# A change to a kernel

A Trainium2 kernel in raw Bass for eight cores. Each change is traced through the code before it is run; then its result is given, and at the end why.

## The inputs

From the reference program:

~~~python
kernel_name = 'mk_macaron_d1_jaxref_1024_02a5f0'
def setup_inputs(seed: int = 0):
    np.random.seed(seed)
    _w = jnp.asarray
    def _L0_attn_setup():
        import jax, jax.numpy as jnp
        import numpy as np
        D_MODEL = 1024
        N_HEADS = 16
        HEAD_DIM = D_MODEL // N_HEADS
        key = jax.random.key(seed)
        ks = jax.random.split(key, 9)
        B, T = (2, 2048)
        s = 1.0 / np.sqrt(D_MODEL)
        x = jax.random.normal(ks[0], (B, T, D_MODEL), dtype=jnp.float32)
        Wq = jax.random.uniform(ks[1], (D_MODEL, D_MODEL), jnp.float32, -s, s)
        bq = jax.random.uniform(ks[2], (D_MODEL,), jnp.float32, -s, s)
        Wk = jax.random.uniform(ks[3], (D_MODEL, D_MODEL), jnp.float32, -s, s)
        bk = jax.random.uniform(ks[4], (D_MODEL,), jnp.float32, -s, s)
        Wv = jax.random.uniform(ks[5], (D_MODEL, D_MODEL), jnp.float32, -s, s)
        bv = jax.random.uniform(ks[6], (D_MODEL,), jnp.float32, -s, s)
        Wp = jax.random.uniform(ks[7], (D_MODEL, D_MODEL), jnp.float32, -s, s)
        bp = jax.random.uniform(ks[8], (D_MODEL,), jnp.float32, -s, s)
        return {'x': x, 'Wq': Wq, 'bq': bq, 'Wk': Wk, 'bk': bk, 'Wv': Wv, 'bv': bv, 'Wp': Wp, 'bp': bp}
    _L0_attn_in = _L0_attn_setup()
    def _L0_ffn_setup():
        import jax, jax.numpy as jnp
        import numpy as np
        E = 8
        K = 2
        D = 1024
        B, N = (4, 4096)
        DC = 512
        key = jax.random.key(seed)
        ks = jax.random.split(key, 6)
        x = jax.random.normal(ks[0], (B, N, D), jnp.float32)
        cond = jax.random.normal(ks[1], (B, N, DC), jnp.float32)
        mask = jnp.ones((B, N), jnp.float32)
        W_shared = jax.random.normal(ks[2], (D, D), jnp.float32) * 0.02
        W_expert = jax.random.normal(ks[3], (D, D), jnp.float32) * 0.02
        W_gate = jax.random.normal(ks[4], (D, E - 1), jnp.float32) * 0.02
        bias = jnp.zeros((D,), jnp.float32)
        return dict(x=x, cond=cond, mask=mask, W_shared=W_shared, W_expert=W_expert, W_gate=W_gate, bias=bias)
    _L0_ffn_in = _L0_ffn_setup()
    _d = {
        "L0_attn_x": _L0_attn_in["x"],
        "L0_attn_Wq": _L0_attn_in["Wq"],
        "L0_attn_bq": _L0_attn_in["bq"],
        "L0_attn_Wk": _L0_attn_in["Wk"],
        "L0_attn_bk": _L0_attn_in["bk"],
        "L0_attn_Wv": _L0_attn_in["Wv"],
        "L0_attn_bv": _L0_attn_in["bv"],
        "L0_attn_Wp": _L0_attn_in["Wp"],
        "L0_attn_bp": _L0_attn_in["bp"],
        "L0_ffn_cond": _L0_ffn_in["cond"],
        "L0_ffn_mask": _L0_ffn_in["mask"],
        "L0_ffn_W_shared": _L0_ffn_in["W_shared"],
        "L0_ffn_W_expert": _L0_ffn_in["W_expert"],
        "L0_ffn_W_gate": _L0_ffn_in["W_gate"],
        "L0_ffn_bias": _L0_ffn_in["bias"],
    }
    _x0 = _d["L0_attn_x"]
    _d["L0_attn_x"] = jax.random.normal(jax.random.fold_in(jax.random.key(seed), 1), (16, 2048, 1024), dtype=_x0.dtype)
    del _x0
    return _d
~~~

## The kernel

This version passes the check below. Parts that the changes do not touch are left out, as marked.

~~~python
import contextlib
import numpy as np
import concourse.bass as bass
import concourse.mybir as mybir
from concourse.bass_utils import run_bass_kernel_spmd
F32 = mybir.dt.float32
BF16 = mybir.dt.bfloat16
AF = mybir.ActivationFunctionType
ALU = mybir.AluOpType
AX = mybir.AxisListType
D = 1024
SEQ = 2048
NSEQ = 2
NCHUNK = 8
NTILE = 32
DCN = 8
HPN = 8
EPS = 1e-5
SCALE = 0.125
BOUND = -0.55 * SCALE
NXA = 6
NXC = 8
NXN = 4
NQK = 4
NST = 6
QUADS = [(i // 4, i % 4, hp, j, i * HPN + hp) for i in range(NCHUNK) for hp in range(HPN)
         for j in range(0, 4 * (i % 4) + 4, 2)]
NQUAD = len(QUADS)
NUNIT = NCHUNK * HPN
START = [0] * (NUNIT + 1)
DIAG = [0] * (NQUAD + 1)
# ... lines 32 to 34 left out
LAG = 2
RING = 10240
LOC, PRED = [], []
# ... lines 38 to 47 left out
def is_end(k):
    return 0 <= k < NQUAD and k + 1 == START[QUADS[k][4] + 1]
def is_diag(k):
    return 0 <= k < NQUAD and DIAG[k + 1] > DIAG[k]
def k_off(c, j):
    return max(0, j - 4 * c) * 128
def ffn_order(l, i):
    out = []
    for t in range(4):
        for h in range(2):
            out.append(("f", l, 4 * i + t, h))
        if t:
            out.append(("sx", l, 4 * i + t - 1))
    out.append(("sx", l, 4 * i + 3))
    return out
def qkv_order(i):
    return ([("q", i, hp) for hp in range(HPN)] + [("k", i, hp) for hp in range(HPN)]
            + [("v", 4 * i + t, h) for t in range(4) for h in range(2)])
def a_order():
    o = []
    o += [("ld", n) for n in range(4)]
    o += [("wl", j) for j in range(NST)]
    o += [("st", n) for n in range(4)] + [("r", 0, 0)] + [("a", 0, n) for n in range(4)]
    for n in range(4):
        o.append(("t", 0, n))
    for dc in range(DCN):
        o += [("ws", dc), ("wl", 2 * dc + NST), ("wl", 2 * dc + 1 + NST)]
        if dc == 4:
            o += [("ld", 4), ("ld", 5)]
    o += [("ga", 0, 0), ("gb", 0, 0)] + ffn_order(0, 0)
    o += [("r", 1, 0)]
    for n in range(4):
        o += [("a", 1, n), ("t", 1, n)]
    o += [("ld", 6), ("ld", 7)]
    o += [("st", n) for n in range(4, 8)] + [("r", 0, 1)]
    for n in range(4, 8):
        o += [("a", 0, n), ("t", 0, n)]
    o += [("ga", 0, 1), ("gb", 0, 1)]
    cast = list(range(16, 48))
    for e in ffn_order(0, 1):
        o.append(e)
        if e[0] == "f":
            j = cast.pop(0)
            o += [("wc", j), ("wl", j + NST)]
    for i in range(NCHUNK):
        aux = {k: [] for k in range(24)}
        if i < 7:
            aux[1].append(("r", 1, i + 1))
            for t in range(4):
                aux[2 + t].append(("a", 1, 4 * i + 4 + t))
                aux[6 + t].append(("t", 1, 4 * i + 4 + t))
        if i < 6:
            for t in range(4):
                aux[4 + t].append(("ld", 4 * i + 8 + t))
                aux[8 + t].append(("st", 4 * i + 8 + t))
                aux[13 + t].append(("a", 0, 4 * i + 8 + t))
                aux[16 + t].append(("t", 0, 4 * i + 8 + t))
            aux[12].append(("r", 0, i + 2))
            aux[20].append(("ga", 0, i + 2))
            aux[22].append(("gb", 0, i + 2))
        for k, e in enumerate(qkv_order(i)):
            o.append(e)
            if cast:
                j = cast.pop(0)
                o += [("wc", j), ("wl", j + NST)]
            o += aux[k]
            if k == 9:
                o.append(("n", 0, i))
            if k == 17:
                o.append(("n", 1, i))
            if k == 19:
                o.append(("b1", i))
            if k == 21:
                o.append(("b2", i))
        if i < 6:
            o += ffn_order(0, i + 2)
    return o
def c_order():
    o = []
    for i in range(NCHUNK):
        before, after = [], []
        if i == 0:
            o += [("xl", t) for t in range(4)]
        if i:
            f = ffn_order(1, i - 1)
            half = len(f) // 2 if i == 7 else 0
            before, after = f[:half], f[half:]
            if i == 7:
                before = [("ga", 1, 6), ("gb", 1, 6)] + before
        if i in (0, 7):
            o += [("ol", i)]
        o += before
        for t in range(4):
            for h in range(2):
                o.append(("p", 4 * i + t, h))
                if 0 < i < 7 and t + h == 1:
                    o.append(("gb" if t else "ga", 1, i - 1))
        if i < 6:
            o += [("ol", i + 1)]
        rest = [("r", 2, i)] + [("a", 2, 4 * i + t) for t in range(4)]
        for e in after:
            o.append(e)
            if e[0] == "f" and rest:
                o.append(rest.pop(0))
        o += rest + [("t", 2, 4 * i + t) for t in range(4)]
        if i < 7:
            o += [("xl", 4 * i + 4 + t) for t in range(4)]
    return o + [("ga", 1, 7), ("gb", 1, 7)] + ffn_order(1, 7)
HEAVY = ("q", "k", "v", "f", "p")
def make_order():
    other = a_order() + c_order()
    out = []
    state = {"k": 0, "avail": 0, "acc": 0.0, "al": 0, "before": 0}
    def loads():
        u = state["al"]
        while u < NUNIT and START[u + 1] <= state["avail"] and START[PRED[u] + 1] <= max(0, state["k"] - LAG):
            out.append(("al", u))
            u += 1
        state["al"] = u
    def step():
        k = state["k"]
        state["k"] += 1
        out.append(("qd", k))
        v = k - LAG
        if is_end(v):
            out.append(("oe", QUADS[v][4]))
        if is_diag(k - 1):
            out.append(("mk", k - 1))
        loads()
        return [("bc", QUADS[v][4])] if is_end(v) else []
    heavy = [e[0] in HEAVY for e in other]
    first = other.index(("v", 3, 1))
    end = len(other) - 1
    left = 24
    while left:
        left -= heavy[end]
        end -= 1
    total = sum(heavy[first + 1:end + 1])
    p = hold = 0
    late = []
    def flush():
        nonlocal late
        out.extend(late)
        late = [("os", e[1]) for e in late if e[0] == "bc"]
    for n, e in enumerate(other):
        if e[0] == "ol":
            while ("os", HPN * e[1] + HPN - 1) not in out:
                if not late:
                    late = step()
                flush()
        out.append(e)
        if e[0] in HEAVY:
            flush()
        if e[0] == "v" and e[1] % 4 == 3 and e[2] == 1:
            state["avail"] = START[HPN * (e[1] // 4) + HPN]
            loads()
            hold, state["before"] = 3, START[HPN * (e[1] // 4)]
        if n > first and heavy[n]:
            p += 1
            hold -= 1
            todo = NQUAD - state["k"]
            rate = todo / max(1, total - p + 1)
            state["acc"] = min(state["acc"] + rate, 2.0)
            while state["acc"] >= 1 and state["k"] < state["avail"] and (
                    hold <= 0 or state["k"] < state["before"]):
                state["acc"] -= 1
                late += step()
    return out
ORDER = make_order()
SHARED = {}
for _e in ORDER:
    if _e[0] in ("t", "ga", "f", "q", "k", "v", "n", "b2", "bc", "p"):
        _m = len(SHARED)
        SHARED[_e] = (_m % 2, _m // 2)
XNUSE = {}
for _e in ORDER:
    if _e[0] == "a":
        XNUSE[_e] = len(XNUSE)
XNENTRY = {v: k for k, v in XNUSE.items()}
def qk_n(i, hp, is_k):
    return 16 * i + 8 * is_k + hp
def build_program():
    nc = bass.Bass("TRN2", target_bir_lowering=False)
    x_in = nc.dram_tensor("x", [NSEQ * SEQ, D], F32, kind="ExternalInput").ap()
    out = nc.dram_tensor("out", [NSEQ * SEQ, D], F32, kind="ExternalOutput").ap()
    wts = nc.dram_tensor("wts", [D, D], F32, kind="ExternalInput").ap()
    wte = nc.dram_tensor("wte", [D, D], F32, kind="ExternalInput").ap()
    wtq = nc.dram_tensor("wtq", [D, D], F32, kind="ExternalInput").ap()
    wtk = nc.dram_tensor("wtk", [D, D], F32, kind="ExternalInput").ap()
    wtv = nc.dram_tensor("wtv", [D, D], F32, kind="ExternalInput").ap()
    wtp = nc.dram_tensor("wtp", [D, D], F32, kind="ExternalInput").ap()
    wg = nc.dram_tensor("wg", [D, 7], F32, kind="ExternalInput").ap()
    b_q = nc.dram_tensor("b_q", [1, D], F32, kind="ExternalInput").ap()
    b_k = nc.dram_tensor("b_k", [1, D], F32, kind="ExternalInput").ap()
    b_v = nc.dram_tensor("b_v", [1, D], F32, kind="ExternalInput").ap()
    b_p = nc.dram_tensor("b_p", [1, D], F32, kind="ExternalInput").ap()
    b_f = nc.dram_tensor("b_f", [1, D], F32, kind="ExternalInput").ap()
    x1d = nc.dram_tensor("x1d", [NTILE, 128, D], F32, kind="Internal").ap()
    qd = nc.dram_tensor("qd", [NSEQ, HPN, 128, SEQ], BF16, kind="Internal").ap()
    kd = nc.dram_tensor("kd", [NSEQ, HPN, 128, SEQ], BF16, kind="Internal").ap()
    vd = nc.dram_tensor("vd", [NSEQ, HPN, 128, 16, 128], BF16, kind="Internal").ap()
    od = nc.dram_tensor("od", [NCHUNK, HPN, 128, 512], BF16, kind="Internal").ap()
    with contextlib.ExitStack() as st:
        def sb(name, shape, dt):
            return st.enter_context(nc.sbuf_tensor(name, shape, dt))
        def sem(name):
            return st.enter_context(nc.semaphore(name))
        WF = sb("WF", [128, DCN, D], BF16)
        WP = sb("WP", [128, DCN, D], BF16)
        WQKV = sb("WQKV", [128, 3, DCN, D], BF16)
        WGT = sb("WGT", [128, DCN, 7], BF16)
        WGS = sb("WGS", [128, DCN, 7], F32)
        BQ = sb("BQ", [128, DCN], F32)
        BK = sb("BK", [128, DCN], F32)
        BV = sb("BV", [128, D], BF16)
        BP = sb("BP", [128, D], BF16)
        BF = sb("BF", [128, D], BF16)
        TRI = sb("TRI", [128, 128], BF16)
        IDE = sb("IDE", [128, 128], BF16)
        ONES = sb("ONES", [128, 128], BF16)
        SEL = sb("SEL", [128, 2, 128], BF16)
        BD = sb("BD", [128, 2, 32], BF16)
        ATT = sb("ATT", [128, NST * 2 * D], BF16)
        PT = sb("PT", [128, 2, 4, 512], BF16)
        OS = sb("OS", [128, 2, 512], F32)
        DSB = sb("DSB", [128, 2, 512], BF16)
        LNR = sb("LNR", [128, 512], F32)
        RR = sb("RR", [128, 2, 512], F32)
        OTT = sb("OTT", [128, 2, 512], BF16)
        XC = sb("XC", [128, NXA, D], F32)
        XN = sb("XN", [128, NXN, D], BF16)
        XT1 = sb("XT1", [128, DCN, 512], BF16)
        XT2 = sb("XT2", [128, 2, DCN, 512], BF16)
        QKS = sb("QKS", [128, NQK, 512], BF16)
        SQ = sb("SQ", [128, 8, 512], BF16)
        VST = sb("VST", [128, 2, D], BF16)
        BNS = sb("BNS", [128, 2, 12], F32)
        MV = sb("MV", [128, 3, 2, 4, 2], F32)
        LV = sb("LV", [128, 3, 4], F32)
        RS = sb("RS", [128, 3, 2, 4], F32)
        GM = sb("GM", [128, 4], F32)
        GD = sb("GD", [128, 4, 8], F32)
        GE = sb("GE", [128, 4, 8], F32)
        G8 = sb("G8", [128, 4, 8], F32)
        GT = sb("GT", [128, 4], F32)
        GR = sb("GR", [128, 4], F32)
        GW = sb("GW", [128, 4, 2], F32)
        GG = sb("GG", [128, 4], F32)
        NQN = sb("NQN", [128, 2, NCHUNK], F32)
        NM = sb("NM", [128, 1], F32)
        NV = sb("NV", [128, 1], F32)
        DG = sb("DG", [128, 128], BF16)
        MB = sb("MB", [128, NCHUNK, 4, 2], F32)
        PS = st.enter_context(nc.psum_tensor("PS", [128, 8, 512], F32))
        S_BANK, O_BANK, D_BANK, SH_BANK = 0, 4, 5, 6
        OTC = WQKV[:, 0, :, :].rearrange("p c (b f) -> p b c f", b=2)
        XCC = WQKV[:, 1:3, :, :].bitcast(F32).rearrange("p a c f -> p (a c) f").rearrange(
            "p (n m) f -> p n (m f)", n=NXC)
        STG = ATT[:, :].bitcast(F32).rearrange("p (n f) -> p n f", n=NST)
        BST = XT2[:, :, :, :].bitcast(F32).rearrange("p a c f -> p (a c f)").rearrange("p (n f) -> p n f", n=4)
        def xtile(l, n):
            return XC[:, n % NXA, :] if l < 2 else XCC[:, n % NXC, :]
        def qtile(u):
            return ATT[:, LOC[u][0]:LOC[u][0] + 512]
        def ktile(u):
            return ATT[:, LOC[u][0] + 512:(LOC[u][0] + LOC[u][1] + 512) // 2]
        def vtile(u):
            return ATT[:, (LOC[u][0] + LOC[u][1] + 512) // 2:LOC[u][1]]
        def ptile(k):
            if k % 3 < 2:
                return PT[:, k % 3, :, :]
            return ATT[:, RING:RING + 2048].rearrange("p (a f) -> p a f", a=4)
        def sbank(e):
            return PS[:, SH_BANK + SHARED[e][0], :]
        g_c = sem("g_const")
        d_b = sem("d_bias")
        v_c = sem("v_const")
        d_wl = [sem("d_wl%d" % i) for i in range(NST)]
        d_xa = [sem("d_xa%d" % i) for i in range(NXA)]
        d_x1 = [sem("d_x1%d" % i) for i in range(NXA)]
        d_xc = [sem("d_xc%d" % i) for i in range(NXC)]
        d_o = [sem("d_o%d" % i) for i in range(NXC)]
        d_qk = [sem("d_qk%d" % i) for i in range(NQK)]
        d_v = [sem("d_v%d" % i) for i in range(2)]
# ... lines 332 to 339 left out
        v_ws = sem("v_wsum")
        v_s = [sem("v_stats%d" % l) for l in range(3)]
        v_a = [sem("v_apply%d" % l) for l in range(3)]
# ... lines 343 to 345 left out
        a_ch = sem("a_chain")
        a_wc = sem("a_wcast")
        a_r = [sem("a_rstd%d" % l) for l in range(3)]
# ... lines 349 to 353 left out
        g_ot = sem("g_ot")
        def filled(e, entry):
            b, m = SHARED[entry]
            e.wait_ge(p_sh[b], m + 1)
        def read_out(e, entry):
            b, m = SHARED[entry]
            e.wait_ge(r_sh[b], m + 1)
        def was_filled(instr, entry):
            instr.then_inc(p_sh[SHARED[entry][0]], 1)
        def was_read(instr, entry):
            instr.then_inc(r_sh[SHARED[entry][0]], 1)
        def gpsimd_program(e):
            n = 0
            def const(instr):
                nonlocal n
                instr.then_inc(g_c, 1)
                n += 1
                e.wait_ge(g_c, n)
# ... lines 372 to 390 left out
            for en in ORDER:
                if en[0] == "a" and en[1] != 1:
                    l, m = en[1], en[2]
                    e.wait_ge(v_c, V_CONST)
                    e.wait_ge(v_a[l], m + 1)
                    x = xtile(l, m)
                    e.tensor_tensor(x, x, BF[:, :], ALU.add).then_inc(g_b[l], 1)
                elif en[0] == "xl":
                    m = en[1]
                    e.wait_ge(d_xc[m % NXC], 16 * (m // NXC + 1))
                    x = xtile(2, m)
                    e.tensor_tensor(x, x, BP[:, :], ALU.add).then_inc(g_b[1], 1)
                elif en[0] in ("q", "k"):
                    m = qk_n(en[1], en[2], en[0] == "k")
# ... lines 405 to 417 left out
        G_CONST = 16
        V_CONST = 3
        def sync_program(e):
            with nc.allow_non_contiguous_dma(reason="small constants"):
                e.dma_start(out=BQ[:, :], in_=b_q.rearrange("o (c p) -> p (o c)", p=128)).then_inc(d_b, 16)
                e.dma_start(out=BK[:, :], in_=b_k.rearrange("o (c p) -> p (o c)", p=128)).then_inc(d_b, 16)
                e.dma_start(out=WGS[:, :, :], in_=wg.rearrange("(c p) g -> p c g", p=128)).then_inc(d_b, 16)
            e.dma_start(out=BST[:, 0, :], in_=b_v.broadcast_to([128, D])).then_inc(d_b, 16)
            e.dma_start(out=BST[:, 1, :], in_=b_p.broadcast_to([128, D])).then_inc(d_b, 16)
            e.dma_start(out=BST[:, 2, :], in_=b_f.broadcast_to([128, D])).then_inc(d_b, 16)
            for en in ORDER:
                if en[0] == "wl" and en[1] < 48:
                    j = en[1]
                    if j < 16:
                        src, dc = (wts, wte)[j % 2], j // 2
                    else:
                        src, dc = (wtq, wtk, wtv, wtp)[(j - 16) // 8], j % 8
                    if j >= NST:
                        if j - NST < 16:
                            e.wait_ge(v_ws, (j - NST) // 2 + 1)
                        else:
                            e.wait_ge(a_wc, j - NST - 15)
                    e.dma_start(out=STG[:, j % NST, :],
                                in_=src[dc * 128:(dc + 1) * 128, :]).then_inc(d_wl[j % NST], 16)
                elif en[0] == "ld":
                    m = en[1]
                    if m >= NXA:
                        e.wait_ge(d_x1[m % NXA], 16 * (m // NXA))
                        e.wait_ge(v_a[1], m - NXA + 1)
                    e.dma_start(out=XC[:, m % NXA, :],
                                in_=x_in[m * 128:(m + 1) * 128, :]).then_inc(d_xa[m % NXA], 16)
                elif en[0] == "sx":
# ... lines 450 to 452 left out
                    if l == 0:
                        e.dma_start(out=x1d[m], in_=XC[:, m % NXA, :]).then_inc(d_x1[m % NXA], 16)
                    else:
                        e.dma_start(out=out[m * 128:(m + 1) * 128, :],
                                    in_=XCC[:, m % NXC, :]).then_inc(d_o[m % NXC], 16)
                elif en[0] in ("q", "k"):
                    i, hp = en[1], en[2]
                    m = qk_n(i, hp, en[0] == "k")
                    dst = qd if en[0] == "q" else kd
                    read_out(e, en)
                    e.dma_start(out=dst[i // 4, hp, :, (i % 4) * 512:(i % 4 + 1) * 512],
# ... lines 464 to 470 left out
                elif en[0] == "al":
# ... lines 472 to 484 left out
                    w = (c + 1) * 512
                    e.dma_start(out=qtile(u), in_=qd[s, hp, :, c * 512:w]).then_inc(d_al[u % 4], 16)
                    e.dma_start(out=ktile(u), in_=kd[s, hp, :, 0:w]).then_inc(d_al[u % 4], 16)
                    e.dma_start(out=vtile(u).rearrange("p (j f) -> p j f", f=128),
                                in_=vd[s, hp, :, 0:4 * c + 4, :]).then_inc(d_al[u % 4], 16)
                elif en[0] == "os":
                    u = en[1]
                    e.wait_ge(g_ot, u + 1)
                    e.dma_start(out=od[u // HPN, u % HPN], in_=OTT[:, u % 2, :]).then_inc(d_os[u % 2], 16)
                elif en[0] == "ol":
# ... lines 495 to 498 left out
                    filled(e, ("v", NTILE - 1, 1))
                    if i >= 2:
                        filled(e, ("p", 4 * (i - 2) + 3, 1))
                    e.dma_start(out=OTC[:, i % 2, :, :],
                                in_=od[i].rearrange("h p f -> p h f")).then_inc(d_ol[i % 2], 16)
                elif en[0] == "xl":
                    m = en[1]
                    filled(e, ("v", NTILE - 1, 1))
                    e.wait_ge(d_x1[m % NXA], 16 * (m // NXA + 1))
                    if m >= NXC:
                        e.wait_ge(d_o[m % NXC], 16 * (m // NXC))
                    e.dma_start(out=XCC[:, m % NXC, :], in_=x1d[m]).then_inc(d_xc[m % NXC], 16)
            for b in range(NXC):
                e.wait_ge(d_o[b], 16 * (NTILE // NXC))
        def tensor_program(e):
            e.wait_ge(g_c, G_CONST)
            e.wait_ge(v_c, V_CONST)
            def bank_free(en):
                b, m = SHARED[en]
                if m:
                    e.wait_ge(r_sh[b], m)
# ... lines 520 to 559 left out
            for en in ORDER:
# ... lines 561 to 567 left out
                elif kind == "t":
                    l, n = en[1], en[2]
                    r = XNUSE[("a", l, n)] % NXN
                    bank_free(en)
                    e.wait_ge(v_a[l], n + 1)
                    pv = sbank(en).bitcast(BF16)
                    for dc in range(DCN):
# ... lines 575 to 588 left out
                elif kind == "f":
                    l, n, h = en[1], en[2], en[3]
                    i, t = divmod(n, 4)
                    x = XT1 if l == 0 else XT2[:, i % 2, :, :]
                    if l == 0 and n == 0 and h == 0:
                        e.wait_ge(v_ws, DCN)
                    bank_free(en)
                    for dc in range(DCN):
                        m = e.matmul(sbank(en), x[:, dc, t * 128:(t + 1) * 128],
                                     WF[:, dc, h * 512:(h + 1) * 512], start=(dc == 0), stop=(dc == DCN - 1))
                    was_filled(m, en)
                elif kind in ("q", "k"):
                    i, hp = en[1], en[2]
                    w = kind == "k"
                    if i == 0 and hp == 0:
                        e.wait_ge(a_wc, 16 if w else 8)
                    bank_free(en)
                    if hp == 0:
# ... lines 607 to 642 left out
                elif kind == "p":
                    n, h = en[1], en[2]
                    i, t = divmod(n, 4)
                    if t == 0 and h == 0:
                        e.wait_ge(d_ol[i % 2], 16 * (i // 2 + 1))
                    if n == 0 and h == 0:
                        e.wait_ge(a_wc, 32)
                    bank_free(en)
                    for hp in range(HPN):
                        m = e.matmul(sbank(en), OTC[:, i % 2, hp, t * 128:(t + 1) * 128],
                                     WP[:, hp, h * 512:(h + 1) * 512], start=(hp == 0), stop=(hp == HPN - 1))
                    was_filled(m, en)
        def vector_program(e):
            nch = 0
            def step(instr):
                nonlocal nch
                instr.then_inc(v_ch, 1)
                nch += 1
                e.wait_ge(v_ch, nch)
            def stats(l, n):
                i, t = divmod(n, 4)
                x = xtile(l, n)
                e.bn_stats(BNS[:, n % 2, 0:6], x[:, 0:512])
                step(e.bn_stats(BNS[:, n % 2, 6:12], x[:, 512:1024]))
                e.bn_aggr(MV[:, l, i % 2, t, :], BNS[:, n % 2, :]).then_inc(v_s[l], 1)
            e.wait_ge(d_b, 16 * 6)
            e.tensor_copy(BV[:, :], BST[:, 0, :])
            e.tensor_copy(BP[:, :], BST[:, 1, :])
            e.tensor_scalar_mul(BF[:, :], BST[:, 2, :], 0.5).then_inc(v_c, 1)
            e.tensor_copy(WGT[:, :, :], WGS[:, :, :]).then_inc(v_c, 1)
            e.memset(PS[:, D_BANK, :], 0.0).then_inc(v_c, 1)
            for en in ORDER:
                kind = en[0]
                if kind == "st":
                    n = en[1]
                    e.wait_ge(d_xa[n % NXA], 16 * (n // NXA + 1))
                    stats(0, n)
                elif kind == "ws":
                    dc = en[1]
                    for j in (2 * dc, 2 * dc + 1):
                        e.wait_ge(d_wl[j % NST], 16 * (j // NST + 1))
                    e.tensor_tensor(WF[:, dc, :], STG[:, (2 * dc) % NST, :], STG[:, (2 * dc + 1) % NST, :],
                                    ALU.add).then_inc(v_ws, 1)
                elif kind == "a":
                    l, n = en[1], en[2]
                    i, t = divmod(n, 4)
                    r = XNUSE[en]
                    e.wait_ge(a_r[l], i + 1)
                    if r >= NXN:
                        filled(e, ("t",) + XNENTRY[r - NXN][1:])
                    e.tensor_scalar(XN[:, r % NXN, :], xtile(l, n), MV[:, l, i % 2, t, 0:1],
                                    RS[:, l, i % 2, t:t + 1], ALU.subtract, ALU.mult).then_inc(v_a[l], 1)
                elif kind == "t":
                    l, n = en[1], en[2]
# ... lines 697 to 781 left out
                elif kind == "oe":
# ... lines 783 to 787 left out
                    e.tensor_copy(OS[:, u % 2, :], PS[:, O_BANK, :])
                    e.tensor_copy(DSB[:, u % 2, :], PS[:, D_BANK, :]).then_inc(v_oe, 1)
                elif kind == "p":
                    n, h = en[1], en[2]
# ... lines 792 to 798 left out
        def scalar_program(e):
            nch = 0
            for en in ORDER:
                kind = en[0]
                if kind == "wc":
                    j = en[1]
                    w, dc = divmod(j - 16, 8)
                    dst = WP[:, dc, :] if w == 3 else WQKV[:, w, dc, :]
                    e.wait_ge(d_wl[j % NST], 16 * (j // NST + 1))
                    e.copy(dst, STG[:, j % NST, :]).then_inc(a_wc, 1)
                elif kind == "r":
                    l, i = en[1], en[2]
                    e.wait_ge(v_s[l], 4 * i + 4)
                    e.activation(LV[:, l, :], MV[:, l, i % 2, :, 1:2].rearrange("p t o -> p (t o)"),
                                 AF.Ln, bias=EPSC).then_inc(a_ch, 1)
                    nch += 1
                    e.wait_ge(a_ch, nch)
                    e.activation(RS[:, l, i % 2, :], LV[:, l, :], AF.Exp, scale=-0.5).then_inc(a_r[l], 1)
                elif kind == "ga":
                    read_out(e, en)
                    e.activation(GE[:, :, 0:7], GD[:, :, 0:7], AF.Exp).then_inc(a_ge, 1)
                elif kind == "qd" and en[1] < NQUAD:
                    k = en[1]
# ... lines 822 to 824 left out
                    for m in range(2):
                        off = k_off(c, j + m)
                        e.wait_ge(p_qk, 2 * k + m + 1)
                        if k > LAG:
                            e.wait_ge(p_pv, k - LAG)
                        e.activation(ptile(k)[:, 2 * m:2 * m + 2, off:512],
                                     PS[:, S_BANK + 2 * m:S_BANK + 2 * m + 2, off:512], AF.Exp,
                                     bias=MB[:, u // HPN, hp % 4, hp // 4:hp // 4 + 1], scale=SCALE).then_inc(a_ex, 1)
                elif kind == "bc":
                    u = en[1]
# ... lines 835 to 839 left out
                    if u >= 2:
                        e.wait_ge(g_ot, u - 1)
                    e.activation(RR[:, u % 2, :], LNR[:, :], AF.Exp, scale=-1.0).then_inc(a_rc, 1)
        EPSC = EPS
        with nc.Block() as block:
# ... lines 845 to 850 left out
_NC_CACHE = {}
def _get_nc():
    if "nc" not in _NC_CACHE:
        _NC_CACHE["nc"] = build_program()
    return _NC_CACHE["nc"]
# ... lines 856 to 876 left out
def kernel(**inputs):
    return run_sharded(inputs["L0_attn_x"], inputs)
~~~

## The check

Each version is built for the chip and then run in the instruction-level simulator with its race detector on. The run must end, and the outputs must be finite and agree with the reference within bounds. A version can fail by a data race, a semaphore race, a deadlock, NaN or inf, wrong values, a read of memory that it has not written, or a refusal by the build. The simulator fills memory that was never written with NaN and refuses most reads of bytes that still belong to an earlier tile. The race detector takes semaphore waits and drains, with what follows from them, as order. Queue order serves between TensorE's matmuls and transposes, except in the row-tile case below; on another engine it does not order a compute instruction's write after an earlier compute instruction's read, whatever the distance. It also counts as data races, when nothing orders them, two engines on one PSUM bank and 32-partition quadrant, reads included; two matmuls from different row tiles of one tiling mode into one bank and quadrant; and two Pool instructions in which different Q7 cores both read or both write the same 16 partitions, the cores being counted from each operand's start partition. A wait on an engine's compute instruction covers its earlier compute instructions. Most reads of SBUF or PSUM bytes last written under another tensor's name are refused, padding included.

## Change 1, to the kernel above

~~~diff
--- before.py
+++ after.py
@@ -19,7 +19,7 @@
 SCALE = 0.125
 BOUND = -0.55 * SCALE
 NXA = 6
-NXC = 8
+NXC = 12
 NXN = 4
 NQK = 4
 NST = 6
@@ -64,52 +64,66 @@
     return ([("q", i, hp) for hp in range(HPN)] + [("k", i, hp) for hp in range(HPN)]
             + [("v", 4 * i + t, h) for t in range(4) for h in range(2)])
 def a_order():
-    o = []
-    o += [("ld", n) for n in range(4)]
-    o += [("wl", j) for j in range(NST)]
-    o += [("st", n) for n in range(4)] + [("r", 0, 0)] + [("a", 0, n) for n in range(4)]
+    o = [("ld", n) for n in range(4)] + [("wl", 0), ("wl", 1), ("bl", 0)] + [("wl", j) for j in range(2, NST)]
+    o += [("st", n) for n in range(4)] + [("r", 0, 0)]
     for n in range(4):
-        o.append(("t", 0, n))
-    for dc in range(DCN):
-        o += [("ws", dc), ("wl", 2 * dc + NST), ("wl", 2 * dc + 1 + NST)]
-        if dc == 4:
-            o += [("ld", 4), ("ld", 5)]
-    o += [("ga", 0, 0), ("gb", 0, 0)] + ffn_order(0, 0)
-    o += [("r", 1, 0)]
+        o += [("a", 0, n), ("t", 0, n)]
+    for m in range(4):
+        o += [("ws", m), ("wl", 2 * m + NST), ("wl", 2 * m + 1 + NST)]
+    o += [("ga", 0, 0), ("gb", 0, 0)]
     for n in range(4):
-        o += [("a", 1, n), ("t", 1, n)]
-    o += [("ld", 6), ("ld", 7)]
-    o += [("st", n) for n in range(4, 8)] + [("r", 0, 1)]
-    for n in range(4, 8):
-        o += [("a", 0, n), ("t", 0, n)]
-    o += [("ga", 0, 1), ("gb", 0, 1)]
+        o += [("f", 0, n, 0), ("ws", 4 + n), ("wl", 2 * n + 8 + NST), ("wl", 2 * n + 9 + NST)]
+        if n == 1:
+            o += [("ld", m) for m in range(4, 8)] + [("bl", 1)]
+    o += [("bc2", 0)]
     cast = list(range(16, 48))
-    for e in ffn_order(0, 1):
-        o.append(e)
-        if e[0] == "f":
+    def one_cast():
+        if cast:
             j = cast.pop(0)
-            o += [("wc", j), ("wl", j + NST)]
+            o.extend([("wc", j), ("wl", j + NST)])
+    for n in range(4):
+        o += [("f", 0, n, 1), ("rt", 1, n)]
+        one_cast()
+        if n:
+            o += [("a", 1, n - 1), ("t", 1, n - 1), ("sx", 0, n - 1)]
+    o += [("a", 1, 3), ("t", 1, 3), ("sx", 0, 3)]
+    for j in range(4):
+        one_cast()
     for i in range(NCHUNK):
         aux = {k: [] for k in range(24)}
+        b = 8 if i == 0 else 1
+        if i == 0:
+            for t in range(4):
+                aux[t].append(("st", 4 + t))
+                aux[4 + t] += [("a", 0, 4 + t), ("t", 0, 4 + t)]
+            aux[3].append(("r", 0, 1))
+            aux[7] += [("ga", 0, 1), ("gb", 0, 1)]
+            for e in ffn_order(0, 1):
+                aux[7].append(e)
         if i < 7:
-            aux[1].append(("r", 1, i + 1))
+            aux[b].append(("r", 1, i + 1))
             for t in range(4):
-                aux[2 + t].append(("a", 1, 4 * i + 4 + t))
-                aux[6 + t].append(("t", 1, 4 * i + 4 + t))
+                aux[b + 1 + t].append(("a", 1, 4 * i + 4 + t))
+                aux[b + (3 if i == 0 else 5) + t].append(("t", 1, 4 * i + 4 + t))
         if i < 6:
+            c = 2 if i == 0 else 0
             for t in range(4):
                 aux[4 + t].append(("ld", 4 * i + 8 + t))
                 aux[8 + t].append(("st", 4 * i + 8 + t))
-                aux[13 + t].append(("a", 0, 4 * i + 8 + t))
-                aux[16 + t].append(("t", 0, 4 * i + 8 + t))
+                aux[13 + c + t].append(("a", 0, 4 * i + 8 + t))
+                aux[16 + c + t].append(("t", 0, 4 * i + 8 + t))
             aux[12].append(("r", 0, i + 2))
-            aux[20].append(("ga", 0, i + 2))
-            aux[22].append(("gb", 0, i + 2))
+            aux[20 + c].append(("ga", 0, i + 2))
+            aux[22 + c // 2].append(("gb", 0, i + 2))
+        if i == 7:
+            aux[4].append(("ol", 0))
+            for t in range(6):
+                aux[6 + 2 * t].append(("xl", t))
+                if t < 4:
+                    aux[9 + 2 * t].append(("xb", t))
         for k, e in enumerate(qkv_order(i)):
             o.append(e)
-            if cast:
-                j = cast.pop(0)
-                o += [("wc", j), ("wl", j + NST)]
+            one_cast()
             o += aux[k]
             if k == 9:
                 o.append(("n", 0, i))
@@ -125,34 +139,46 @@
 def c_order():
     o = []
     for i in range(NCHUNK):
-        before, after = [], []
-        if i == 0:
-            o += [("xl", t) for t in range(4)]
-        if i:
-            f = ffn_order(1, i - 1)
-            half = len(f) // 2 if i == 7 else 0
-            before, after = f[:half], f[half:]
-            if i == 7:
-                before = [("ga", 1, 6), ("gb", 1, 6)] + before
-        if i in (0, 7):
-            o += [("ol", i)]
-        o += before
-        for t in range(4):
-            for h in range(2):
-                o.append(("p", 4 * i + t, h))
-                if 0 < i < 7 and t + h == 1:
-                    o.append(("gb" if t else "ga", 1, i - 1))
-        if i < 6:
-            o += [("ol", i + 1)]
-        rest = [("r", 2, i)] + [("a", 2, 4 * i + t) for t in range(4)]
-        for e in after:
-            o.append(e)
-            if e[0] == "f" and rest:
-                o.append(rest.pop(0))
-        o += rest + [("t", 2, 4 * i + t) for t in range(4)]
+        fs = ffn_order(1, i - 1) if i else []
         if i < 7:
-            o += [("xl", 4 * i + 4 + t) for t in range(4)]
-    return o + [("ga", 1, 7), ("gb", 1, 7)] + ffn_order(1, 7)
+            o += [("xl", n) for n in range(max(6, 4 * i + 4), 4 * i + 8)]
+            for t in range(4):
+                for h in range(2):
+                    o.append(("p", 4 * i + t, h))
+                    if i and t + h == 1:
+                        o.append(("gb" if t else "ga", 1, i - 1))
+            if i < 6:
+                o += [("ol", i + 1)]
+            rest = [[("r", 2, i)]] + [[("a", 2, 4 * i + t)] for t in range(4)]
+            for e in fs:
+                o.append(e)
+                if e[0] == "f" and rest:
+                    o += rest.pop(0)
+            for e in rest:
+                o += e
+            o += [("t", 2, 4 * i + t) for t in range(4)]
+            o += [("xb", n) for n in range(max(6, 4 * i + 4) if i else 4, 4 * i + 8)]
+        else:
+            o += [("ga", 1, 6), ("gb", 1, 6), ("ol", 7)]
+            half = fs.index(("f", 1, 26, 0))
+            o += fs[:half]
+            for t in range(4):
+                o.append(("p", 28 + t, 0))
+                if t:
+                    o.append(("a", 2, 27 + t))
+                o += [("p", 28 + t, 1), ("rt", 2, 28 + t)]
+                if t:
+                    o.append(("t", 2, 27 + t))
+            for e in fs[half:]:
+                o.append(e)
+                if e == ("f", 1, 26, 0):
+                    o.append(("a", 2, 31))
+                if e == ("f", 1, 26, 1):
+                    o.append(("t", 2, 31))
+                if e == ("f", 1, 27, 0):
+                    o.append(("ga", 1, 7))
+            o += [("gb", 1, 7)] + ffn_order(1, 7)
+    return o
 HEAVY = ("q", "k", "v", "f", "p")
 def make_order():
     other = a_order() + c_order()
@@ -224,6 +250,15 @@
     if _e[0] == "a":
         XNUSE[_e] = len(XNUSE)
 XNENTRY = {v: k for k, v in XNUSE.items()}
+RCOUNT = {}
+_n = [0, 0, 0]
+for _e in ORDER:
+    if _e[0] in ("r", "rt"):
+        _n[_e[1]] += 1
+        for _t in range(4) if _e[0] == "r" else [_e[2]]:
+            RCOUNT[_e[1], 4 * _e[2] + _t if _e[0] == "r" else _t] = _n[_e[1]]
+def x_home(n):
+    return (n, 0) if n < 8 else ((n - 8) % NXA, (n - 8) // NXA + 1)
 def qk_n(i, hp, is_k):
     return 16 * i + 8 * is_k + hp
 def build_program():
@@ -300,13 +335,18 @@
         MB = sb("MB", [128, NCHUNK, 4, 2], F32)
         PS = st.enter_context(nc.psum_tensor("PS", [128, 8, 512], F32))
         S_BANK, O_BANK, D_BANK, SH_BANK = 0, 4, 5, 6
-        OTC = WQKV[:, 0, :, :].rearrange("p c (b f) -> p b c f", b=2)
         XCC = WQKV[:, 1:3, :, :].bitcast(F32).rearrange("p a c f -> p (a c) f").rearrange(
-            "p (n m) f -> p n (m f)", n=NXC)
+            "p (n m) f -> p n (m f)", n=8)
+        XP = PT[:, :, :, :].bitcast(F32).rearrange("p a b f -> p a (b f)")
         STG = ATT[:, :].bitcast(F32).rearrange("p (n f) -> p n f", n=NST)
         BST = XT2[:, :, :, :].bitcast(F32).rearrange("p a c f -> p (a c f)").rearrange("p (n f) -> p n f", n=4)
         def xtile(l, n):
-            return XC[:, n % NXA, :] if l < 2 else XCC[:, n % NXC, :]
+            b = x_home(n)[0] if l < 2 else n % NXC
+            if b < NXA:
+                return XC[:, b, :]
+            return XP[:, b - NXA, :] if l < 2 else XCC[:, b - NXA, :]
+        def otc(i):
+            return XT1[:, :, :] if i % 2 == 0 else WQKV[:, 0, :, 0:512]
         def qtile(u):
             return ATT[:, LOC[u][0]:LOC[u][0] + 512]
         def ktile(u):
@@ -321,10 +361,12 @@
             return PS[:, SH_BANK + SHARED[e][0], :]
         g_c = sem("g_const")
         d_b = sem("d_bias")
+        d_g = sem("d_gate")
+        d_f = sem("d_ffbias")
         v_c = sem("v_const")
         d_wl = [sem("d_wl%d" % i) for i in range(NST)]
-        d_xa = [sem("d_xa%d" % i) for i in range(NXA)]
-        d_x1 = [sem("d_x1%d" % i) for i in range(NXA)]
+        d_xa = [sem("d_xa%d" % i) for i in range(8)]
+        d_x1 = [sem("d_x1%d" % i) for i in range(8)]
         d_xc = [sem("d_xc%d" % i) for i in range(NXC)]
         d_o = [sem("d_o%d" % i) for i in range(NXC)]
         d_qk = [sem("d_qk%d" % i) for i in range(NQK)]
@@ -391,12 +433,13 @@
             for en in ORDER:
                 if en[0] == "a" and en[1] != 1:
                     l, m = en[1], en[2]
-                    e.wait_ge(v_c, V_CONST)
+                    e.wait_ge(v_c, 3)
                     e.wait_ge(v_a[l], m + 1)
                     x = xtile(l, m)
                     e.tensor_tensor(x, x, BF[:, :], ALU.add).then_inc(g_b[l], 1)
-                elif en[0] == "xl":
+                elif en[0] == "xb":
                     m = en[1]
+                    e.wait_ge(v_c, V_CONST)
                     e.wait_ge(d_xc[m % NXC], 16 * (m // NXC + 1))
                     x = xtile(2, m)
                     e.tensor_tensor(x, x, BP[:, :], ALU.add).then_inc(g_b[1], 1)
@@ -416,45 +459,52 @@
                     e.tensor_tensor(OTT[:, u % 2, :], OS[:, u % 2, :], RR[:, u % 2, :],
                                     ALU.mult).then_inc(g_ot, 1)
         G_CONST = 16
-        V_CONST = 3
+        V_CONST = 4
         def sync_program(e):
-            with nc.allow_non_contiguous_dma(reason="small constants"):
-                e.dma_start(out=BQ[:, :], in_=b_q.rearrange("o (c p) -> p (o c)", p=128)).then_inc(d_b, 16)
-                e.dma_start(out=BK[:, :], in_=b_k.rearrange("o (c p) -> p (o c)", p=128)).then_inc(d_b, 16)
-                e.dma_start(out=WGS[:, :, :], in_=wg.rearrange("(c p) g -> p c g", p=128)).then_inc(d_b, 16)
-            e.dma_start(out=BST[:, 0, :], in_=b_v.broadcast_to([128, D])).then_inc(d_b, 16)
-            e.dma_start(out=BST[:, 1, :], in_=b_p.broadcast_to([128, D])).then_inc(d_b, 16)
-            e.dma_start(out=BST[:, 2, :], in_=b_f.broadcast_to([128, D])).then_inc(d_b, 16)
             for en in ORDER:
                 if en[0] == "wl" and en[1] < 48:
                     j = en[1]
                     if j < 16:
-                        src, dc = (wts, wte)[j % 2], j // 2
+                        h, m = divmod(j // 2, 4)
+                        src = (wts, wte)[j % 2].rearrange("(c p) o -> p c o", p=128)[
+                            :, 2 * m:2 * m + 2, h * 512:(h + 1) * 512]
+                        dst = STG[:, j % NST, :].rearrange("p (c f) -> p c f", c=2)
                     else:
-                        src, dc = (wtq, wtk, wtv, wtp)[(j - 16) // 8], j % 8
+                        dc = j % 8
+                        src = (wtq, wtk, wtv, wtp)[(j - 16) // 8][dc * 128:(dc + 1) * 128, :]
+                        dst = STG[:, j % NST, :]
                     if j >= NST:
                         if j - NST < 16:
                             e.wait_ge(v_ws, (j - NST) // 2 + 1)
                         else:
                             e.wait_ge(a_wc, j - NST - 15)
-                    e.dma_start(out=STG[:, j % NST, :],
-                                in_=src[dc * 128:(dc + 1) * 128, :]).then_inc(d_wl[j % NST], 16)
+                    e.dma_start(out=dst, in_=src).then_inc(d_wl[j % NST], 16)
+                elif en[0] == "bl":
+                    with nc.allow_non_contiguous_dma(reason="small constants"):
+                        if en[1] == 0:
+                            e.dma_start(out=WGS[:, :, :], in_=wg.rearrange("(c p) g -> p c g", p=128)).then_inc(d_g, 16)
+                            e.dma_start(out=BST[:, 2, :], in_=b_f.broadcast_to([128, D])).then_inc(d_f, 16)
+                        else:
+                            e.dma_start(out=BST[:, 0, :], in_=b_v.broadcast_to([128, D])).then_inc(d_b, 16)
+                            e.dma_start(out=BST[:, 1, :], in_=b_p.broadcast_to([128, D])).then_inc(d_b, 16)
+                            e.dma_start(out=BQ[:, :], in_=b_q.rearrange("o (c p) -> p (o c)", p=128)).then_inc(d_b, 16)
+                            e.dma_start(out=BK[:, :], in_=b_k.rearrange("o (c p) -> p (o c)", p=128)).then_inc(d_b, 16)
                 elif en[0] == "ld":
                     m = en[1]
-                    if m >= NXA:
-                        e.wait_ge(d_x1[m % NXA], 16 * (m // NXA))
-                        e.wait_ge(v_a[1], m - NXA + 1)
-                    e.dma_start(out=XC[:, m % NXA, :],
-                                in_=x_in[m * 128:(m + 1) * 128, :]).then_inc(d_xa[m % NXA], 16)
+                    b, use = x_home(m)
+                    if use:
+                        e.wait_ge(d_x1[b], 16 * use)
+                        e.wait_ge(v_a[1], (m - 8 if use == 1 else m - NXA) + 1)
+                    e.dma_start(out=xtile(0, m), in_=x_in[m * 128:(m + 1) * 128, :]).then_inc(d_xa[b], 16)
                 elif en[0] == "sx":
                     l, m = en[1], en[2]
                     read_out(e, ("f", l, m, 0))
                     read_out(e, ("f", l, m, 1))
                     if l == 0:
-                        e.dma_start(out=x1d[m], in_=XC[:, m % NXA, :]).then_inc(d_x1[m % NXA], 16)
+                        e.dma_start(out=x1d[m], in_=xtile(0, m)).then_inc(d_x1[x_home(m)[0]], 16)
                     else:
                         e.dma_start(out=out[m * 128:(m + 1) * 128, :],
-                                    in_=XCC[:, m % NXC, :]).then_inc(d_o[m % NXC], 16)
+                                    in_=xtile(2, m)).then_inc(d_o[m % NXC], 16)
                 elif en[0] in ("q", "k"):
                     i, hp = en[1], en[2]
                     m = qk_n(i, hp, en[0] == "k")
@@ -496,23 +546,29 @@
                     u = i * HPN + HPN - 1
                     e.wait_ge(d_os[u % 2], 16 * (u // 2 + 1))
                     e.wait_ge(d_os[(u - 1) % 2], 16 * ((u - 1) // 2 + 1))
-                    filled(e, ("v", NTILE - 1, 1))
                     if i >= 2:
                         filled(e, ("p", 4 * (i - 2) + 3, 1))
-                    e.dma_start(out=OTC[:, i % 2, :, :],
+                    else:
+                        filled(e, ("v", NTILE - 1, 1) if i else ("f", 0, NTILE - 1, 1))
+                    e.dma_start(out=otc(i),
                                 in_=od[i].rearrange("h p f -> p h f")).then_inc(d_ol[i % 2], 16)
                 elif en[0] == "xl":
                     m = en[1]
-                    filled(e, ("v", NTILE - 1, 1))
-                    e.wait_ge(d_x1[m % NXA], 16 * (m // NXA + 1))
-                    if m >= NXC:
+                    b, use = x_home(m)
+                    e.wait_ge(d_x1[b], 16 * (use + 1))
+                    if m < NXA:
+                        e.wait_ge(d_x1[m], 16 * 5)
+                        e.wait_ge(v_a[1], NTILE)
+                    elif m < NXC:
+                        filled(e, ("v", NTILE - 1, 1))
+                    else:
                         e.wait_ge(d_o[m % NXC], 16 * (m // NXC))
-                    e.dma_start(out=XCC[:, m % NXC, :], in_=x1d[m]).then_inc(d_xc[m % NXC], 16)
+                    e.dma_start(out=xtile(2, m), in_=x1d[m]).then_inc(d_xc[m % NXC], 16)
             for b in range(NXC):
-                e.wait_ge(d_o[b], 16 * (NTILE // NXC))
+                e.wait_ge(d_o[b], 16 * ((NTILE - 1 - b) // NXC + 1))
         def tensor_program(e):
             e.wait_ge(g_c, G_CONST)
-            e.wait_ge(v_c, V_CONST)
+            e.wait_ge(v_c, 2)
             def bank_free(en):
                 b, m = SHARED[en]
                 if m:
@@ -590,8 +646,8 @@
                     l, n, h = en[1], en[2], en[3]
                     i, t = divmod(n, 4)
                     x = XT1 if l == 0 else XT2[:, i % 2, :, :]
-                    if l == 0 and n == 0 and h == 0:
-                        e.wait_ge(v_ws, DCN)
+                    if l == 0 and n == 0:
+                        e.wait_ge(v_ws, 4 * h + 4)
                     bank_free(en)
                     for dc in range(DCN):
                         m = e.matmul(sbank(en), x[:, dc, t * 128:(t + 1) * 128],
@@ -649,7 +705,7 @@
                         e.wait_ge(a_wc, 32)
                     bank_free(en)
                     for hp in range(HPN):
-                        m = e.matmul(sbank(en), OTC[:, i % 2, hp, t * 128:(t + 1) * 128],
+                        m = e.matmul(sbank(en), otc(i)[:, hp, t * 128:(t + 1) * 128],
                                      WP[:, hp, h * 512:(h + 1) * 512], start=(hp == 0), stop=(hp == HPN - 1))
                     was_filled(m, en)
         def vector_program(e):
@@ -665,29 +721,35 @@
                 e.bn_stats(BNS[:, n % 2, 0:6], x[:, 0:512])
                 step(e.bn_stats(BNS[:, n % 2, 6:12], x[:, 512:1024]))
                 e.bn_aggr(MV[:, l, i % 2, t, :], BNS[:, n % 2, :]).then_inc(v_s[l], 1)
-            e.wait_ge(d_b, 16 * 6)
-            e.tensor_copy(BV[:, :], BST[:, 0, :])
-            e.tensor_copy(BP[:, :], BST[:, 1, :])
+            e.memset(PS[:, D_BANK, :], 0.0).then_inc(v_c, 1)
+            e.wait_ge(d_g, 16)
+            e.tensor_copy(WGT[:, :, :], WGS[:, :, :]).then_inc(v_c, 1)
+            e.wait_ge(d_f, 16)
             e.tensor_scalar_mul(BF[:, :], BST[:, 2, :], 0.5).then_inc(v_c, 1)
-            e.tensor_copy(WGT[:, :, :], WGS[:, :, :]).then_inc(v_c, 1)
-            e.memset(PS[:, D_BANK, :], 0.0).then_inc(v_c, 1)
             for en in ORDER:
                 kind = en[0]
                 if kind == "st":
                     n = en[1]
-                    e.wait_ge(d_xa[n % NXA], 16 * (n // NXA + 1))
+                    e.wait_ge(d_xa[x_home(n)[0]], 16 * (x_home(n)[1] + 1))
                     stats(0, n)
+                elif kind == "bc2":
+                    e.wait_ge(d_b, 16 * 4)
+                    e.tensor_copy(BV[:, :], BST[:, 0, :])
+                    e.tensor_copy(BP[:, :], BST[:, 1, :]).then_inc(v_c, 1)
                 elif kind == "ws":
-                    dc = en[1]
-                    for j in (2 * dc, 2 * dc + 1):
+                    h, m = divmod(en[1], 4)
+                    a, b = 2 * en[1], 2 * en[1] + 1
+                    for j in (a, b):
                         e.wait_ge(d_wl[j % NST], 16 * (j // NST + 1))
-                    e.tensor_tensor(WF[:, dc, :], STG[:, (2 * dc) % NST, :], STG[:, (2 * dc + 1) % NST, :],
+                    e.tensor_tensor(WF[:, 2 * m:2 * m + 2, h * 512:(h + 1) * 512],
+                                    STG[:, a % NST, :].rearrange("p (c f) -> p c f", c=2),
+                                    STG[:, b % NST, :].rearrange("p (c f) -> p c f", c=2),
                                     ALU.add).then_inc(v_ws, 1)
                 elif kind == "a":
                     l, n = en[1], en[2]
                     i, t = divmod(n, 4)
                     r = XNUSE[en]
-                    e.wait_ge(a_r[l], i + 1)
+                    e.wait_ge(a_r[l], RCOUNT[l, n])
                     if r >= NXN:
                         filled(e, ("t",) + XNENTRY[r - NXN][1:])
                     e.tensor_scalar(XN[:, r % NXN, :], xtile(l, n), MV[:, l, i % 2, t, 0:1],
@@ -814,6 +876,15 @@
                     nch += 1
                     e.wait_ge(a_ch, nch)
                     e.activation(RS[:, l, i % 2, :], LV[:, l, :], AF.Exp, scale=-0.5).then_inc(a_r[l], 1)
+                elif kind == "rt":
+                    l, n = en[1], en[2]
+                    i, t = divmod(n, 4)
+                    e.wait_ge(v_s[l], n + 1)
+                    e.activation(LV[:, l, t:t + 1], MV[:, l, i % 2, t, 1:2],
+                                 AF.Ln, bias=EPSC).then_inc(a_ch, 1)
+                    nch += 1
+                    e.wait_ge(a_ch, nch)
+                    e.activation(RS[:, l, i % 2, t:t + 1], LV[:, l, t:t + 1], AF.Exp, scale=-0.5).then_inc(a_r[l], 1)
                 elif kind == "ga":
                     read_out(e, en)
                     e.activation(GE[:, :, 0:7], GD[:, :, 0:7], AF.Exp).then_inc(a_ge, 1)
@@ -825,6 +896,10 @@
                     for m in range(2):
                         off = k_off(c, j + m)
                         e.wait_ge(p_qk, 2 * k + m + 1)
+                        if k == 0:
+                            e.wait_ge(v_a[1], 8)
+                            e.wait_ge(d_x1[6], 16)
+                            e.wait_ge(d_x1[7], 16)
                         if k > LAG:
                             e.wait_ge(p_pv, k - LAG)
                         e.activation(ptile(k)[:, 2 * m:2 * m + 2, off:512],
~~~

### Trace

1. Hunks in order.
 - NXC goes from 8 to 12.
 - `a_order` is rewritten: `bl`, `bc2`, `rt`, chunk 0 run by output halves, and early `ol`, `xl`, `xb` at i=7.
 - `c_order` is rewritten, with a finer tail for chunk 7.
 - RCOUNT and `x_home` are new.
 - OTC is replaced by `otc` (XT1 / WQKV), and XP is a view of PT.
 - d_g and d_f are new; d_xa and d_x1 have 8 entries.
 - gpsimd adds BP at `xb`, and V_CONST is 4.
 - Sync: constants, half-column weight loads, `ld`, `sx`, `ol`, `xl` and final waits change.
 - Tensor waits v_c 2 and v_ws 4/8.
 - Vector: constants, `bc2`, `ws` and RCOUNT change. Scalar: `rt` and waits at k == 0.

2. Weights. Load j uses `divmod(j // 2, 4)`, and `ws` e uses slots 2e and 2e+1 with the same divmod.
 - e=0 reads j 0,1 into WF chunks 0,1, columns 0:512. e=5 reads j 10,11 into chunks 2,3, columns 512:1024. e=7 reads j 14,15.
 - Load 14 is issued after `ws` 4 and waits v_ws 5. Load 21 waits v_ws 8.
 - Tensor waits v_ws 4 before ("f",0,0,0) and 8 before ("f",0,0,1), in queue order. The halves do not overlap, so a late `ws` does not touch columns being read.

3. Casts. There are 4 in the second half loop, 4 after it and 24 in i=0, so 32. Before q(0,0) 8 are listed, and before k(0,0) 16, matching `a_wc` 8 and 16. Load 22 waits a_wc 1. The last cast falls right after ("v",3,1), where 8+24 put it before. The `al` waits are partly left out, but the cast order they face is unchanged.

4. Constants. v_c counts memset 1, WGT 2, BF 3, bc2 4. Tensor needs D_BANK and WGT: 2. gpsimd's BF add waits 3 and its BP add waits 4. d_g and d_f reach 16 with one DMA each, and d_b waits for all 64 of four DMAs. The Trainium skill's DMA page says only the full count means landed; every wait here is full.

5. Does reusing BST's bytes race? BST 0,1 are XT2 slot 0, read by the `bc2` copies and later overwritten by t(1,0). Vector queue order would not order that write. But a(1,0) follows `bc2`, increments v_a[1], tensor's t waits `v_a[l], n + 1`, and the evacuation follows the fill. The wait on a(1,0) covers `bc2`. BST 2 is in slot 1, first overwritten by t(1,4), and closes the same way.

6. XP. PT is 2 slots of 2048 bf16, so 2 slots of 1024 fp32, holding tiles 6 and 7.
 - Writers are `ld` 6,7, then the gpsimd add and the FFN evacuation. The final readers are a(1,6), a(1,7) and the two stores.
 - The first exponent into PT is k=0, which waits v_a[1] 8 and d_x1[6], d_x1[7] 16. k=1 follows those waits on the scalar queue.
 - a(1,7) is at i=0 position 12 and sx 7 at position 7, both before any `qd`, so no cycle.
 - The constants of gpsimd_program are left out. The third probability slot lies in ATT under the STG loads, so a start-up fill of these tiles is not indicated.

7. XC ring. Tiles 8, 14, 20, 26 use slot 0 after tile 0, hence five stores and 80.
 - `ld` 8 waits d_x1[0] 16 and v_a[1] 1. `ld` 14 waits 32 and v_a[1] 9. In i=1, a(1,8) is at position 2 and `ld` 14 at position 6; sx 8 came after i=0. No block.
 - `ld` 31: slot 5, use 4, d_x1[5] 64, v_a[1] 26. a(1,25) is at i=5 position 3, this load at position 7.

8. Phase C tiles. `xl` 0..5 wait `16 * 5` and v_a[1] 32. a(1,28..31) are in i=6 and sx 28..31 follow i=5, so at i=7 all are earlier in ORDER. `xl` 6..11 wait for v(31,1), since XCC lies on the K and V weights; indices stay at most 5 of 8. `xl` 12 is at i=2 and waits d_o[0] 16, stored within i=1. Final counts: b=0 and b=7 give 3, b=8 gives 2, which matches tiles 8 and 20.

9. `xb` order is 0..3, 4..7, 8..11 up to 28..31, so g_b[1] still counts tiles in order. `xl` 6,7 precede `xb` 6,7. The p evacuation's waits are left out.

10. `otc`. Slot XT1 waits for f(0,31,1) on tensor, and the gate matmuls on XT1 precede it in that queue. Slot 1 lies on the Q weights and waits v(31,1). Later loads wait for p of i-2. At i=7 position 4 the quads of units 0..7 are long issued, so `ol` 0 adds no early steps.

11. RCOUNT. Layer 1: rt gives 1..4, then r(1,1) gives 5. Layer 2: r gives 1..7, then rt 8..11. rt(2,28) writes LV, which r(2,6) read; a(2,24) waited for that r and precedes stats(2,28), for which rt waits v_s 29. Ordered.

12. BNS parity. Every stats group has four tiles, starts even and ends odd, so consecutive stats always alternate slots, and each `step` covers the aggregate two back. No same-slot neighbours arise across layers.

13. XN ring and i=0 schedule. a(1,4..7) are at 9..12, t at 11..14; a(0,8..11) at 15..18, t at 18..21. At 18, t(0,8) is appended before a(0,11); a(0,8..11) wait for t(1,4..7), at 11..14, so none of them waits on a later t.

14. Tail. p(28,1), rt 28, a(2,28) after p(29,0), t after p(29,1). ga(1,7) follows t(2,31) but comes before f(1,27,1), whose gate belongs to chunk 6. Does ga overwrite GG? The printed scalar half writes only GE; the vector half is left out, and gb(1,7) comes after all chunk 6 f entries. Nothing printed shows a fault. Heavies after `ol` 7: 4+8+4+8 = 24, the number `left` skips.

15. Forecast. No fault follows from printed lines. The riskiest new access is the use of PT as tiles 6 and 7, closed by the k == 0 waits on v_a[1] 8 and both d_x1. The remaining doubt is the hidden gate and evacuation code at the tail. A pass is expected.

Verdict before the run: it passes the check (chance of passing: 79 in 100).

### Result

The version passed the check. It also gave the right result on a Trainium2 chip.

## Why change 1 passed

A near version failed with a data race:

~~~text
RaceCondition: Single-core race (core 0)
READ(XC) without proper synchronization with prior op WRITE(XC) which is Pool instruction #232, but this READ is only synchronized with Pool instructions through #231.
Prior Instruction I-18556 :  PL TensorTensor out=[dt.float32@XC_set+4096:[[6144, 128], [1, 1024]]] in=[dt.float32@XC_set+4096:[[6144, 128], [1, 1024]], dt.bfloat16@BP_set:[[1024, 128], [1, 1024]]] op=AluOpType.add  update:S[g_biasp]++1
Current Instruction I-18582 :  PL TensorTensor out=[dt.float32@XC_set+4096:[[6144, 128], [1, 1024]]] in=[dt.float32@XC_set+4096:[[6144, 128], [1, 1024]], dt.bfloat16@BP_set:[[1024, 128], [1, 1024]]] op=AluOpType.add  update:S[g_biasp]++1
~~~

From that version to this one:

~~~diff
--- before.py
+++ after.py
@@ -120,5 +120,6 @@
             for t in range(6):
                 aux[6 + 2 * t].append(("xl", t))
-                aux[9 + 2 * t if t < 4 else 23].append(("xb", t))
+                if t < 4:
+                    aux[9 + 2 * t].append(("xb", t))
         for k, e in enumerate(qkv_order(i)):
             o.append(e)
~~~

Phase C's bias add rewrites a tile in place, so each tile must appear in exactly one `xb` entry.

In this version the i == 7 block emits `xb` 0..3 under `if t < 4:`. `c_order` supplies 4..7 at i = 0 through `range(max(6, 4 * i + 4) if i else 4, 4 * i + 8)`, then 8..11 up to 28..31. Each of the 32 tiles gets one add.

The near version also appended `xb` 4 and 5 at position 23, while `c_order` still began at 4. Both tiles got a second add of BP. The message shows this: two Pool adds with the same XC output, the same input and BP. Its offset 4096, read in elements like the row step 6144 = 6 × 1024, is slot 4, so likely tile 4.

Before each add the printed branch waits only for `v_c` and `d_xc[m % NXC]`. Neither covers the earlier add, so the second read "is only synchronized with Pool instructions through #231". The check's statement gives the rule: order comes from semaphore waits and drains.

The two duplicates would also add BP twice and raise the `g_b[1]` count by two, a wrong value on a chip as well (not run).

Tiles 6 and 7 in PT are kept right by the `k == 0` waits on `v_a[1]` 8 and both `d_x1` semaphores.

The trace in hindsight. Step 9 decided it: its list 0..3, 4..7, 8..11 up to 28..31 names each tile once, which is what the near version broke. It used the list for the `g_b[1]` count and did not ask about a second in-place add.



Steps 3, 9, 12 and 14 leaned on left-out lines: the `al` waits, the p evacuation's waits, the stats calls for layers 1 and 2, and the vector half of `ga`. Step 10's "long issued" was not counted. The pass settles the tail doubt of step 14 for the simulator, and the correct chip result is separate evidence.

To carry over. When entries of an in-place Pool update are split between two list builders, enumerate the indices from both and check that each tile appears once; a repeat is a double add and, with no wait or explicit drain between the two, an unordered read after write.
